# A change to a kernel

A Trainium2 kernel in Tile. Each change is traced through the code before it is run; then its result is given, and at the end why.

## The inputs

From the reference program:

~~~python
kernel_name = 'mk_hybrid_d1_jaxref_r8_591ad9'
~~~

The reference program's inputs, by name, type and shape:

~~~text
L0_attn_a_hidden_states: float32 [8, 512, 128]
L0_attn_a_ln_weight: float32 [128]
L0_attn_a_ln_bias: float32 [128]
L0_attn_a_k_weight: float32 [512, 128]
L0_attn_a_q_weight: float32 [512, 128]
L0_attn_a_bias: float32 [128]
L0_attn_b_w_qkv: float32 [384, 128]
L0_attn_b_w_out: float32 [128, 128]
L0_ffn_gate_w: float32 [128, 8]
L0_ffn_gate_b: float32 [8]
L0_ffn_w1: float32 [8, 128, 512]
L0_ffn_b1: float32 [8, 512]
L0_ffn_w2: float32 [8, 512, 128]
L0_ffn_b2: float32 [8, 128]
L0_ffn_ws1: float32 [128, 512]
L0_ffn_bs1: float32 [512]
L0_ffn_ws2: float32 [512, 128]
L0_ffn_bs2: float32 [128]
~~~

## The kernel

This version passes the check below. Parts that the changes do not touch are left out, as marked.

~~~python
import math
from contextlib import ExitStack
import concourse.bass as bass
import concourse.tile as tile
from concourse import mybir
from concourse.masks import make_identity
from concourse._compat import with_exitstack
F32 = mybir.dt.float32
F32R = mybir.dt.float32r
BF16 = mybir.dt.bfloat16
I32 = mybir.dt.int32
AF = mybir.ActivationFunctionType
ALU = mybir.AluOpType
AX = mybir.AxisListType
PSUM = bass.MemoryType.PSUM
SP = mybir.EngineType.SP
PE = mybir.EngineType.PE
ACT = mybir.EngineType.Activation
DVE = mybir.EngineType.DVE
POOL = mybir.EngineType.Pool
P = 128
NB = 8
T = 4
S = P * T
NT = NB * T
TOK = NB * S
I = 512
IC = I // P
E = 8
HID = 512
HC = HID // P
NH = 16
HD = P // NH
RT = 256
NTILE = 2 * TOK // RT + E - 1
REG = TOK + RT
ROWS = E * REG + (E - 1) * RT
CX = P + 2
# ... lines 39 to 42 left out
B_1 = B_2 + P
NW = B_1 + HC
S_MAX = 1.0 - 1e-06
LN_EPS = 1e-05
LN2_EPS = 1e-12
THREE = ((0, 0), (0, 1), (1, 0))
@with_exitstack
def model_kernel(
    ctx: ExitStack,
    tc: tile.TileContext,
    hidden: bass.AP,
    ln_w: bass.AP,
    ln_b: bass.AP,
    k_w: bass.AP,
    q_w: bass.AP,
    a_bias: bass.AP,
    w_qkv: bass.AP,
    w_out: bass.AP,
    gate_w: bass.AP,
    gate_b: bass.AP,
    w1: bass.AP,
    b1: bass.AP,
    w2: bass.AP,
    b2: bass.AP,
    ws1: bass.AP,
    bs1: bass.AP,
    ws2: bass.AP,
    bs2: bass.AP,
    out: bass.AP,
):
    nc = tc.nc
    const = ctx.enter_context(tc.tile_pool(name="const", bufs=1))
    work = ctx.enter_context(tc.tile_pool(name="work", bufs=2))
    small = ctx.enter_context(tc.tile_pool(name="small", bufs=3))
    ps_mm = ctx.enter_context(tc.tile_pool(name="ps_mm", bufs=3, space=PSUM))
    ps_y = ctx.enter_context(tc.tile_pool(name="ps_y", bufs=2, space=PSUM))
    ps_tr = ctx.enter_context(tc.tile_pool(name="ps_tr", bufs=2, space=PSUM))
# ... lines 80 to 86 stand in the diff
    kw = fixed([P, IC, P], "kw")
    nc.sync.dma_start(out=kw, in_=k_w.rearrange("(p c) d -> p c d", c=IC))
    load_x(1)
    lnw_bc = fixed([P, P], "lnw_bc")
    nc.sync.dma_start(out=lnw_bc, in_=ln_w.partition_broadcast(P))
    lnb_bc = fixed([P, P], "lnb_bc")
    nc.sync.dma_start(out=lnb_bc, in_=ln_b.partition_broadcast(P))
    bias_bc = fixed([P, P], "bias_bc")
    nc.sync.dma_start(out=bias_bc, in_=a_bias.partition_broadcast(P))
    qw = fixed([P, IC, P], "qw")
    nc.sync.dma_start(out=qw, in_=q_w.rearrange("(p c) d -> p c d", c=IC))
    for b in range(2, NB):
        load_x(b)
    gw_sb = fixed([P, E], "gw_sb")
    nc.sync.dma_start(out=gw_sb, in_=gate_w)
    gb_bc = fixed([P, E], "gb_bc")
    nc.sync.dma_start(out=gb_bc, in_=gate_b.partition_broadcast(P))
    b1_rows = fixed([(E + 1) * HC, P], "b1_rows")
    nc.sync.dma_start(out=b1_rows[: E * HC], in_=b1.rearrange("e (c p) -> (e c) p", p=P))
    nc.sync.dma_start(out=b1_rows[E * HC :], in_=bs1.rearrange("(c p) -> c p", p=P))
    ws1_sb = work.tile([P, HID], F32, tag="xn", name="ws1_sb")
    nc.sync.dma_start(out=ws1_sb, in_=ws1)
    ws2_sb = fixed([P, HC, P], "ws2_sb")
    nc.sync.dma_start(out=ws2_sb, in_=ws2.rearrange("(c p) d -> p c d", p=P))
    wr = fixed([P, E, NW], "wr")
    nc.sync.dma_start(out=wr[:, :, :W_2], in_=w1.rearrange("e d f -> d e f"))
    for e in range(E):
        nc.sync.dma_start(
            out=wr[:, e, W_2:B_2].rearrange("p (c d) -> p c d", c=HC),
            in_=w2[e].rearrange("(c p) d -> p c d", p=P),
        )
        nc.sync.dma_start(out=wr[:, e, B_2:B_1], in_=b2[e].partition_broadcast(P))
    bs2_bc = fixed([P, P], "bs2_bc")
    nc.sync.dma_start(out=bs2_bc, in_=bs2.partition_broadcast(P))
    wqkv_rows = fixed([P, 3, P], "wqkv_rows")
    nc.sync.dma_start(out=wqkv_rows, in_=w_qkv.rearrange("(j p) d -> p j d", p=P))
    wout_rows = fixed([P, P], "wout_rows")
    nc.sync.dma_start(out=wout_rows, in_=w_out)
    ident = fixed([P, P], "ident")
    make_identity(nc, ident)
    def constant(value, name, n=1):
        t = fixed([P, n], name)
# ... lines 129 to 135 stand in the diff
        for base, channel, pattern in (first, last):
            nc.gpsimd.affine_select(
                out=t, in_=t, compare_op=ALU.is_ge, fill=0.0, base=base,
                pattern=pattern, channel_multiplier=channel,
            )
    def numbers(shape, pattern, name, base=0, channel=0):
        t = fixed(shape, name)
        nc.gpsimd.iota(
            t, pattern=pattern, base=base, channel_multiplier=channel,
            allow_small_or_imprecise_dtypes=True,
        )
        return t
    before = fixed([P, P], "before", BF16)
    nc.gpsimd.memset(before, 1.0)
    nc.gpsimd.affine_select(
        out=before, in_=before, compare_op=ALU.is_ge, fill=0.0, base=-1,
        pattern=[[1, P]], channel_multiplier=-1,
    )
    ones = fixed([P, P], "ones", BF16)
    nc.gpsimd.memset(ones, 1.0)
    rank = numbers([P, E], [[-1, E]], "rank", base=E)
    expert = numbers([P, E], [[1, E]], "expert")
    region = numbers([P, E], [[REG, E]], "region")
    limits = numbers([P, TOK // RT], [[RT, TOK // RT]], "limits")
    tiles = numbers([P, NTILE], [[1, NTILE]], "tiles")
    tile_row = numbers([P, NTILE], [[RT, NTILE]], "tile_row")
    token2 = numbers([P, NB, T], [[2 * S, NB], [2, T]], "token2", channel=2 * T)
    upto = fixed([P, E, E], "upto")
    nc.gpsimd.memset(upto, 1.0)
    nc.gpsimd.affine_select(
        out=upto, in_=upto, compare_op=ALU.is_ge, fill=0.0, base=0,
        pattern=[[1, E], [-1, E]], channel_multiplier=0,
    )
    mask = fixed([P, NH, HD], "mask")
    nc.gpsimd.memset(mask, 1.0)
    within(mask, (0, 1, [[-HD, NH], [0, HD]]), (HD - 1, -1, [[HD, NH], [0, HD]]))
    own = fixed([P, E], "own")
    nc.gpsimd.memset(own, 1.0)
    within(own, (0, 1, [[-P // E, E]]), (P // E - 1, -1, [[P // E, E]]))
    row0 = numbers([P, 1], [[0, 1]], "row0", channel=PR)
    shift = fixed([P, E], "shift")
    nc.vector.tensor_scalar(shift, expert, float(REG - RT), None, op0=ALU.mult)
    nc.vector.tensor_mul(shift, shift, own)
    pad0 = fixed([P, 1], "pad0")
    nc.vector.tensor_reduce(pad0, shift, AX.X, ALU.add)
    nc.vector.tensor_add(pad0, pad0, row0)
    pad = fixed([P, PR, CX], "pad")
    nc.gpsimd.memset(pad, 0.0)
    to2 = numbers([P, PR], [[2, PR]], "to2", base=2 * (TOK + P * PR), channel=2 * PR)
    nc.vector.tensor_copy(pad[:, :, P], to2)
    xs = [nc.dram_tensor(f"xs{i}", [ROWS, CX], F32).ap() for i in range(2)]
    ys = [nc.dram_tensor(f"ys{i}", [YROWS, P], F32).ap() for i in range(2)]
    for i in range(2):
        nc.sync.dma_start(
            out=xs[i][E * REG :].rearrange("(p r) c -> p r c", r=PR),
            in_=pad[: (E - 1) * RT // PR],
        )
    nc.vector.tensor_scalar_add(pad[:, :, P], to2, float(-2 * P * PR))
    def transposes(sources, name):
        n = sources[0].shape[0]
        pt = ps_tr.tile([P, S], F32, tag="tr", name=f"tr_{name}")
        for j, src in enumerate(sources):
            nc.tensor.transpose(pt[:, j * P : j * P + n], src, ident[:n, :n])
        return pt[:, : (len(sources) - 1) * P + n]
# ... lines 200 to 310 stand in the diff
            for c in range(IC):
                nc.tensor.matmul(
# ... lines 313 to 328 stand in the diff
    gw_hl = fixed([P, 2, E], "gw_hl", F32R)
    ws1_hl = fixed([P, 2, HID], "ws1_hl", F32R)
    def lay_out():
        parts(gw_hl, gw_sb)
        parts(ws1_hl, ws1_sb)
        nc.vector.tensor_copy(b1T, transposes([b1_rows], "b1"))
        nc.vector.tensor_copy(
            wr[:, :, B_1:], b1T[:, : E * HC].rearrange("p (e c) -> p e c", c=HC)
        )
        nc.gpsimd.tensor_add(
            wr[:, :, B_2:B_1], wr[:, :, B_2:B_1], bs2_bc[:, None, :].to_broadcast([P, E, P])
        )
        nc.scalar.copy(
            wqkvT.rearrange("p j d -> p (j d)"),
            transposes([wqkv_rows[:, j] for j in range(3)], "wqkv"),
        )
        nc.vector.tensor_copy(woutT, transposes([wout_rows], "wout"))
    mid = ctx.enter_context(tc.tile_pool(name="mid", bufs=2))
    tops = fixed([P, 2, NT], "tops")
    probs = fixed([P, 2, NT], "probs")
    count = fixed([P, E], "count", BF16)
    x_hl = {}
    def scatter(group, dst, rows, src):
        i = nc.gpsimd.indirect_dma_start(
            out=dst[:], out_offset=bass.IndirectOffsetOnAxis(ap=rows, axis=0),
            in_=src, in_offset=None,
# ... lines 355 to 394 stand in the diff
            )
        first_largest(0)
        nc.vector.scalar_tensor_tensor(
            lg, in0=oh[:, 0], scalar=-3e38, in1=lg, op0=ALU.mult, op1=ALU.add
        )
        first_largest(1)
        both = small.tile(full, BF16, tag="both", name=f"both_{name}")
# ... lines 402 to 410 stand in the diff
        )
# ... lines 412 to 432 stand in the diff
        hT = mid.tile([P, HC, S], F32, tag="hTs", name=f"hTs_{name}")
        for c in range(HC):
            h_ps = ps_mm.tile([P, S], F32, tag="mm", name=f"hs_{name}_{c}")
            for n, (i, j) in enumerate(THREE):
                nc.tensor.matmul(
                    h_ps, lhsT=ws1_hl[:, i, c * P : (c + 1) * P], rhs=hl[:, j],
# ... lines 439 to 445 stand in the diff
                nc.tensor.matmul(
# ... lines 447 to 453 stand in the diff
        c_ps = ps_one.tile([P, E], F32, tag="one", name=f"c_{layer}")
        nc.tensor.matmul(c_ps, lhsT=ones, rhs=count, start=True, stop=True)
        cnt = fresh([P, E], "cnt")
        nc.vector.tensor_copy(cnt, c_ps)
        pads = fresh([P, E], "pads")
        nc.vector.tensor_mul(pads, cnt, own)
        pad1 = fresh([P, 1], "pad1")
        nc.vector.tensor_reduce(pad1, pads, AX.X, ALU.add)
        pad_row = fresh([P, 1], "pad_row", I32)
        nc.vector.tensor_add(pad_row, pad1, pad0)
        scatter(f"to_experts{layer}", xs[layer], pad_row, pad.rearrange("p r c -> p (r c)"))
        M = TOK // RT
        over = fresh([P, E, M], "over")
        nc.vector.tensor_tensor(
            over, cnt[:, :, None].to_broadcast([P, E, M]),
            limits[:, None, :].to_broadcast([P, E, M]), ALU.is_gt,
        )
        nt = fresh([P, E], "nt")
        nc.vector.tensor_reduce(nt, over, AX.X, ALU.add)
        ends = fresh([P, E, E], "ends")
        nc.vector.tensor_mul(ends, upto, nt[:, None, :].to_broadcast([P, E, E]))
        end = fresh([P, E], "end")
        nc.vector.tensor_reduce(end, ends, AX.X, ALU.add)
        full = [P, NTILE, E]
        past = fresh(full, "past")
        nc.vector.tensor_tensor(
            past, tiles[:, :, None].to_broadcast(full), end[:, None, :].to_broadcast(full),
            ALU.is_ge,
        )
        of = fresh([P, NTILE], "of")
        nc.vector.tensor_reduce(of, past, AX.X, ALU.add)
        nc.vector.tensor_mul(past, past, nt[:, None, :].to_broadcast(full))
        begin = fresh([P, NTILE], "begin")
        nc.vector.tensor_reduce(begin, past, AX.X, ALU.add)
        where = fresh([P, 2, NTILE], "where", I32)
        nc.vector.tensor_scalar_min(where[:, 0], of, float(E - 1))
        r = fresh([P, NTILE], "r")
        nc.vector.scalar_tensor_tensor(
            r, in0=of, scalar=float(REG), in1=tile_row, op0=ALU.mult, op1=ALU.add
        )
        nc.vector.scalar_tensor_tensor(
            where[:, 1], in0=begin, scalar=float(-RT), in1=r, op0=ALU.mult, op1=ALU.add
        )
        return of, where
    def routed(layer, of, where, ring):
        def fetch(i):
            why = "computed on the chip, in range for any counts"
            r = nc.values_load(
                where[0:1, 1, i : i + 1], engines=[SP], min_val=0, max_val=ROWS - RT,
                skip_runtime_bounds_check_because=why,
            )
            e = nc.values_load(
                where[0:1, 0, i : i + 1], engines=[SP], min_val=0, max_val=E - 1,
                skip_runtime_bounds_check_because=why,
            )
            xt = ring.tile([P, 2, CX], F32, tag="xt", name=f"xt_{layer}_{i}", bufs=5)
            nc.sync.dma_start(
                out=xt, in_=xs[layer][bass.ds(r, RT)].rearrange("(p j) c -> p j c", j=2)
            )
            ws = ring.tile([P, NW], F32, tag="ws", name=f"ws_{layer}_{i}", bufs=5)
            nc.sync.dma_start(out=ws, in_=wr[:, bass.ds(e, 1)].rearrange("p a n -> p (a n)"))
            return xt, ws
        def output_part(i, j, xt, ws, hT, y_ps, y):
            for c in range(HC):
                nc.tensor.matmul(
                    y_ps[:, j], lhsT=hT[:, c, j * P : (j + 1) * P],
                    rhs=ws[:, W_2 + c * P : W_2 + (c + 1) * P],
                    start=(c == 0), stop=(c == HC - 1),
                )
        def send(i, j, ws, y_ps, y, to):
            nc.vector.tensor_add(y[:, j], y_ps[:, j], ws[:, B_2:B_1])
            scatter(f"to_tokens{layer}", ys[layer], to[:, j : j + 1], y[:, j])
        def hidden_part(i, m, w_hl, hl):
            h_ps = ps_mm.tile([P, 2, RT], F32, tag="mm", name=f"h_{layer}_{i}_{m}")
            for q in range(2):
                c = 2 * m + q
                for n, (a, v) in enumerate(THREE):
                    nc.tensor.matmul(
                        h_ps[:, q], lhsT=w_hl[:, a, c * P : (c + 1) * P], rhs=hl[:, v],
                        start=(n == 0), stop=(n == 2),
                    )
            return h_ps
# ... lines 536 to 542 stand in the diff
        def split(i):
            w_hl[i] = ring.tile([P, 2, HID], F32R, tag="w_hl", name=f"w_hl_{layer}_{i}")
            parts(w_hl[i], fetched[i][1][:, :W_2])
        def turned(i):
            xt = fetched[i][0]
            return transposes([xt[:, j, :P] for j in range(2)], f"t{layer}_{i}")
        def turn(i, pt):
            t_hl[i] = ring.tile([P, 2, RT], F32R, tag="t_hl", name=f"t_hl_{layer}_{i}")
            parts(t_hl[i], pt)
        with tc.manual_schedule(engines={PE, ACT, DVE}):
            turn(0, turned(0))
            split(0)
            for i in range(NTILE + 1):
                p = i - 1
                if i + AHEAD < NTILE:
                    fetched[i + AHEAD] = fetch(i + AHEAD)
                if i < NTILE:
                    hT[i] = ring.tile([P, HC, RT], F32, tag="hT", name=f"hT_{layer}_{i}")
                    h0 = hidden_part(i, 0, w_hl[i], t_hl[i])
                if i + 1 < NTILE:
                    pt = turned(i + 1)
                if p >= 0:
                    xt, ws = fetched[p]
                    y_ps = ps_y.tile([P, 2, P], F32, tag="y", name=f"y_{layer}_{p}")
                    y = ring.tile([P, 2, P], F32, tag="yo", name=f"yo_{layer}_{p}", bufs=3)
                    to = ring.tile([P, 2], I32, tag="to", name=f"to_{layer}_{p}", bufs=3)
                    output_part(p, 0, xt, ws, hT[p], y_ps, y)
                if i < NTILE:
                    h1 = hidden_part(i, 1, w_hl[i], t_hl[i])
                if p >= 0:
                    output_part(p, 1, xt, ws, hT[p], y_ps, y)
                if i < NTILE:
                    gelu(i, 0, h0, fetched[i][1], hT[i])
                if p >= 0:
                    nc.vector.scalar_tensor_tensor(
                        to, in0=xt[:, :, P + 1], scalar=of[:, p : p + 1], in1=xt[:, :, P],
                        op0=ALU.not_equal, op1=ALU.add,
                    )
                if i + 1 < NTILE:
                    turn(i + 1, pt)
                    split(i + 1)
                if p >= 0:
                    send(p, 0, ws, y_ps, y, to)
                if i < NTILE:
                    gelu(i, 1, h1, fetched[i][1], hT[i])
                if p >= 0:
# ... lines 589 to 595 stand in the diff
    def fetch_y(layer, b, pool):
        y = pool.tile([P, T, 2, P], F32, tag="y2", name=f"y2_{layer}_{b}", bufs=3)
        nc.sync.dma_start(
            out=y,
            in_=ys[layer][2 * S * b : 2 * S * (b + 1)].rearrange(
                "(p t k) d -> p t k d", t=T, k=2
            ),
        )
        return y
    def combine(layer, b, y):
        for t in range(T):
            i = b * T + t
            for k in range(2):
                nc.vector.scalar_tensor_tensor(
# ... lines 610 to 632 stand in the diff
        for m in range(T // 2):
            kv_ps = ps_mm.tile([P, 2, 2 * P], F32, tag="mm", name=f"kv_ps_{b}_{m}")
            for r in range(2):
                t = 2 * m + r
                nc.tensor.matmul(
                    kv_ps[:, r], lhsT=xnT[:, t * P : (t + 1) * P],
                    rhs=wqkvT[:, 1:3].rearrange("p j d -> p (j d)"), start=True, stop=True,
# ... lines 640 to 645 stand in the diff
                m_ps, lhsT=kf[:, t], rhs=vv[:, t], start=(t == 0), stop=(t == T - 1)
            )
        kvx = pool.tile([P, P + NH], F32, tag="kvx", name=f"kvx_{b}")
        nc.vector.tensor_mul(kvx[:, :P], m_ps[:, :P], mask2)
# ... lines 650 to 655 stand in the diff
            for r in range(2):
                t = 2 * m + r
                nc.tensor.matmul(
                    n_ps[:, r, : P + NH], lhsT=qf[:, t * P : (t + 1) * P], rhs=kvx,
                    start=True, stop=True,
                )
            den = small.tile([P, 2, NH], F32, tag="den", name=f"den_{b}_{m}")
            nc.vector.tensor_scalar_max(den, n_ps[:, :, P : P + NH], 1e-06)
            nc.vector.reciprocal(den, den)
            for r in range(2):
                nc.vector.tensor_mul(
                    ao[:, 2 * m + r].rearrange("p (h e) -> p h e", e=HD),
# ... lines 668 to 715 stand in the diff
        softmax()
        for b in range(NB):
            combine(1, b, fetch_y(1, b, opool))
            nc.sync.dma_start(out=out[b].rearrange("(p t) d -> p t d", t=T), in_=x[b])
_INS = [
    "L0_attn_a_hidden_states",
    "L0_attn_a_ln_weight",
    "L0_attn_a_ln_bias",
    "L0_attn_a_k_weight",
    "L0_attn_a_q_weight",
    "L0_attn_a_bias",
    "L0_attn_b_w_qkv",
    "L0_attn_b_w_out",
    "L0_ffn_gate_w",
    "L0_ffn_gate_b",
    "L0_ffn_w1",
    "L0_ffn_b1",
    "L0_ffn_w2",
    "L0_ffn_b2",
    "L0_ffn_ws1",
    "L0_ffn_bs1",
    "L0_ffn_ws2",
    "L0_ffn_bs2",
]
_OUTS = [((8, 512, 128), "float32")]
def kernel(**inputs):
    import numpy as _np
    import concourse.bacc as _bacc
    import concourse.tile as _tile
    from concourse import mybir as _mybir
    from concourse.bass_utils import run_bass_kernel_spmd as _run
    nc = _bacc.Bacc("TRN2", target_bir_lowering=False, num_devices=1)
    arrays, args = {}, []
    for name in _INS:
        a = _np.ascontiguousarray(inputs[name])
        arrays[f"in_{name}_dram"] = a
        args.append(
            nc.dram_tensor(
                f"in_{name}_dram", a.shape, _mybir.dt.from_np(a.dtype), kind="ExternalInput"
            ).ap()
        )
    for i, (shape, dtype) in enumerate(_OUTS):
        dt = _mybir.dt.from_np(_np.dtype(dtype))
        args.append(nc.dram_tensor(f"out_{i}_dram", shape, dt, kind="ExternalOutput").ap())
    with _tile.TileContext(nc) as tc:
        model_kernel(tc, *args)
    r = _run(nc, [arrays], core_ids=[0])
    return r.results[0]["out_0_dram"]
~~~

## The check

Each version is built for the chip and then run in the instruction-level simulator with its race detector on. The run must end, and the outputs must be finite and agree with the reference within bounds. A version can fail by a data race, a semaphore race, a deadlock, NaN or inf, wrong values, a read of memory that it has not written, or a refusal by the build. The simulator fills memory that was never written with NaN and refuses most reads of bytes that still belong to an earlier tile. Tile gives a tile its slot at its first write; tiles of one tag take their slots in the order in which the code first writes them, while other ready work may be reordered; a deadlock over slots is found when the kernel is built.

## Change 1, to the kernel above

~~~diff
--- before.py
+++ after.py
@@ -80,7 +80,8 @@
     ps_one = ctx.enter_context(tc.tile_pool(name="ps_one", bufs=1, space=PSUM))
     def fixed(shape, name, dt=F32):
         return const.tile(shape, dt, tag=name, name=name)
-    x = [fixed([P, T, P], f"x{b}") for b in range(NB)]
+    pairs = [fixed([P, 2, T, P], f"x{g}") for g in range(NB // 2)]
+    x = [pairs[b // 2][:, b % 2] for b in range(NB)]
     def load_x(b):
         nc.sync.dma_start(out=x[b], in_=hidden[b].rearrange("(p t) d -> p t d", t=T))
     load_x(0)
@@ -129,7 +130,9 @@
         nc.gpsimd.memset(t, value)
         return t
     one = constant(1.0, "one")
-    half = constant(-0.5, "half", T)
+    half = constant(-0.5, "half", 2 * T)
+    zero = constant(0.0, "zero")
+    scrap = fixed([P, 1], "scrap")
     alpha = (2.0 / math.pi) ** 1.125
     sq_bias = constant(alpha * math.pi / 4.0, "sq_bias")
     def within(t, first, last):
@@ -200,111 +203,119 @@
     def parts(dst, src):
         nc.scalar.copy(dst[:, 0], src)
         nc.vector.tensor_sub(dst[:, 1], src, dst[:, 0].bitcast(F32))
-    def inverse_root(r, src, floor, name):
+    def inverse_root(r, src, floor=None):
         if floor is not None:
             nc.vector.tensor_scalar_max(r, src, floor)
             src = r
         nc.gpsimd.tensor_tensor(r, src, half[:, : r.shape[-1]], op=ALU.pow)
+    def column(what, name, n=T):
+        return small.tile([P, n], F32, tag=f"{what}{n}", name=f"{what}_{name}")
+    def stats(srcs, name):
+        n = len(srcs)
+        st = small.tile([P, n, 6], F32, tag=f"bnst{n}", name=f"st_{name}")
+        mv = small.tile([P, n, 2], F32, tag=f"mv{n}", name=f"mv_{name}")
+        for i, src in enumerate(srcs):
+            nc.vector.bn_stats(st[:, i], src)
+        for i in range(n):
+            nc.vector.bn_aggr(mv[:, i], st[:, i])
+        return mv
+    def inverse_std(mv, name):
+        r = column("rstd", name, mv.shape[1])
+        nc.vector.tensor_scalar_add(r, mv[:, :, 1], LN_EPS)
+        inverse_root(r, r)
         return r
-    def stats(xb, name):
-        st = small.tile([P, T, 6], F32, tag="bnst", name=f"st_{name}")
-        mv = small.tile([P, T, 2], F32, tag="mv", name=f"mv_{name}")
-        for t in range(T):
-            nc.vector.bn_stats(st[:, t], xb[:, t])
-            nc.vector.bn_aggr(mv[:, t], st[:, t])
-        return mv
-    def column(what, name):
-        return small.tile([P, T], F32, tag=what, name=f"{what}_{name}")
-    def layer_norm(dst, xb, name):
-        mv = stats(xb, name)
-        r = column("rstd", name)
-        nc.vector.tensor_scalar_add(r, mv[:, :, 1], LN_EPS)
-        inverse_root(r, r, None, name)
-        for t in range(T):
-            nc.vector.tensor_scalar(
-                dst[:, t], xb[:, t], mv[:, t, 0:1], r[:, t : t + 1],
-                op0=ALU.subtract, op1=ALU.mult,
-            )
-    last = []
-    def in_turn(*args, **kwargs):
-        if not last:
-            last.append(nc.scalar.activation(*args, **kwargs))
-            return
-        with tc.issue_after(last[-1].ins):
-            last.append(nc.scalar.activation(*args, **kwargs))
+    def normalise(engine, dsts, srcs, mv, r):
+        for i, (dst, src) in enumerate(zip(dsts, srcs)):
+            engine.tensor_scalar(
+                dst, src, mv[:, i, 0:1], r[:, i : i + 1], op0=ALU.subtract, op1=ALU.mult
+            )
+    def tokens(t, blocks):
+        return [t[:, j, i] for j in range(len(blocks)) for i in range(T)]
     kT = fixed([P, IC, P], "kT")
     def keys():
-        ksq = work.tile([P, IC, P], F32, tag="sq", name="ksq")
+        ksq = spool.tile([P, IC, P], F32, tag="sq", name="ksq", bufs=1)
         nc.scalar.activation(ksq, kw, AF.Square)
         kss = column("ss", "k")
         nc.vector.tensor_reduce(kss, ksq, AX.X, ALU.add)
-        rk = inverse_root(column("rn", "k"), kss, 1e-24, "k")
+        rk = column("rn", "k")
+        inverse_root(rk, kss, 1e-24)
+        yield
         for c in range(IC):
             nc.vector.tensor_scalar_mul(kw[:, c], kw[:, c], rk[:, c : c + 1])
         nc.vector.tensor_copy(
             kT.rearrange("p c i -> p (c i)"), transposes([kw[:, c] for c in range(IC)], "k")
         )
-    def queries(b):
-        mean = column("mean", f"q{b}")
-        nc.vector.tensor_reduce(mean, x[b], AX.X, ALU.add)
-        nc.vector.tensor_scalar_mul(mean, mean, -1.0 / P)
-        q = work.tile([P, T, P], F32, tag="q", name=f"q_{b}")
-        for t in range(T):
-            nc.vector.tensor_scalar_add(q[:, t], x[b][:, t], mean[:, t : t + 1])
-        mv = stats(q, f"q{b}")
-        r = column("rstd", f"q{b}")
+        yield
+    def queries(g):
+        n = 2 * T
+        wide = [P, 2, T, P]
+        name = f"q{g}"
+        q = spool.tile(wide, F32, tag="q", name=f"q_{g}", bufs=2)
+        nc.vector.tensor_sub(q, pairs[g], pairs[g][:, :, :, 0:1].to_broadcast(wide))
+        rows = tokens(q, range(2))
+        mv = stats(rows, name)
+        r = column("rstd", name, n)
         nc.vector.tensor_scalar(
             r, mv[:, :, 1], LN2_EPS, LN2_EPS * LN_EPS, op0=ALU.mult, op1=ALU.add
         )
         nc.vector.tensor_add(r, r, mv[:, :, 1])
-        inverse_root(r, r, None, f"q{b}")
-        for t in range(T):
-            nc.vector.tensor_scalar(
-                q[:, t], q[:, t], mv[:, t, 0:1], r[:, t : t + 1],
-                op0=ALU.subtract, op1=ALU.mult,
-            )
-        wide = [P, T, P]
-        nc.gpsimd.tensor_mul(q, q, lnw_bc[:, None, :].to_broadcast(wide))
-        nc.gpsimd.tensor_add(q, q, lnb_bc[:, None, :].to_broadcast(wide))
-        sq = work.tile(wide, F32, tag="sq", name=f"sqq_{b}")
-        ss = column("ss", f"q{b}")
-        for t in range(T):
+        inverse_root(r, r)
+        nc.vector.tensor_add(
+            pairs[g], pairs[g], bias_bc[:, None, None, :].to_broadcast(wide)
+        )
+        yield
+        normalise(nc.gpsimd, rows, rows, mv, r)
+        nc.gpsimd.tensor_mul(q, q, lnw_bc[:, None, None, :].to_broadcast(wide))
+        nc.gpsimd.tensor_add(q, q, lnb_bc[:, None, None, :].to_broadcast(wide))
+        yield
+        sq = spool.tile([P, P], F32, tag="sq1", name=f"sqq_{g}", bufs=1)
+        ss = column("ss", name, n)
+        for i, row in enumerate(rows):
             nc.vector.scalar_tensor_tensor(
-                sq[:, t], in0=q[:, t], scalar=1.0, in1=q[:, t], op0=ALU.mult, op1=ALU.mult,
-                accum_out=ss[:, t : t + 1],
-            )
-        rq = inverse_root(column("rn", f"q{b}"), ss, 1e-24, f"q{b}")
-        for t in range(T):
-            nc.vector.tensor_scalar_mul(q[:, t], q[:, t], rq[:, t : t + 1])
-        nc.gpsimd.tensor_add(x[b], x[b], bias_bc[:, None, :].to_broadcast(wide))
-        qT = work.tile([P, S], F32, tag="qT", name=f"qT_{b}")
-        nc.scalar.copy(qT, transposes([q[:, t] for t in range(T)], f"q{b}"))
-        return qT
-    def scores(pool, b, qT):
-        u = pool.tile([P, IC, S], F32, tag="u", name=f"u_{b}")
-        for c in range(IC):
-            s_ps = ps_mm.tile([P, S], F32, tag="mm", name=f"s_{b}_{c}")
-            nc.tensor.matmul(s_ps, lhsT=kT[:, c], rhs=qT, start=True, stop=True)
-            nc.vector.tensor_scalar(
-                u[:, c], s_ps, -S_MAX, S_MAX, op0=ALU.max, op1=ALU.min
-            )
-        return u
-    def weights(pool, blocks, us):
-        vs = [pool.tile([P, IC, S], F32, tag="v", name=f"v_{b}") for b in blocks]
-        for u, v in zip(us, vs):
-            in_turn(v, u, AF.Ln, bias=one, scale=1.0)
-            in_turn(u, u, AF.Ln, bias=one, scale=-1.0)
-            nc.vector.tensor_sub(u, v, u)
-        for u, v in zip(us, vs):
-            in_turn(u, u, AF.Tanh, scale=0.25)
-            in_turn(u, u, AF.Arctan)
-            in_turn(v, u, AF.Square, bias=sq_bias, scale=alpha)
-            in_turn(v, v, AF.Square)
-            in_turn(v, v, AF.Square)
+                sq, in0=row, scalar=1.0, in1=row, op0=ALU.mult, op1=ALU.mult,
+                accum_out=ss[:, i : i + 1],
+            )
+        rq = column("rn", name, n)
+        inverse_root(rq, ss, 1e-24)
+        yield
+        nc.vector.tensor_mul(
+            q.rearrange("p j t d -> p (j t) d"), q.rearrange("p j t d -> p (j t) d"),
+            rq[:, :, None].to_broadcast([P, n, P]),
+        )
+        qT = spool.tile([P, 2, S], F32, tag="qT", name=f"qT_{g}", bufs=1)
+        for j in range(2):
+            nc.scalar.copy(qT[:, j], transposes(rows[j * T : (j + 1) * T], f"q{g}_{j}"))
+        yield
+        for j in range(2):
+            b = 2 * g + j
+            us[b] = spool.tile([P, IC, S], F32, tag="u", name=f"u_{b}", bufs=3)
+            for c in range(IC):
+                s_ps = ps_mm.tile([P, S], F32, tag="mm", name=f"s_{b}_{c}")
+                nc.tensor.matmul(s_ps, lhsT=kT[:, c], rhs=qT[:, j], start=True, stop=True)
+                nc.vector.tensor_scalar(
+                    us[b][:, c], s_ps, -S_MAX, S_MAX, op0=ALU.max, op1=ALU.min
+                )
+            yield
+    us = {}
+    def logs(b):
+        v = spool.tile([P, IC, S], F32, tag="v", name=f"v_{b}", bufs=2)
+        nc.scalar.activation(v, us[b], AF.Ln, bias=one, scale=1.0)
+        nc.scalar.activation(us[b], us[b], AF.Ln, bias=one, scale=-1.0)
+        return v
+    def log_ratio(b, v):
+        nc.vector.tensor_sub(us[b], v, us[b])
+    def angle(b):
+        nc.scalar.activation(us[b], us[b], AF.Tanh, scale=0.25)
+        nc.scalar.activation(us[b], us[b], AF.Arctan)
+    def power(b, v, i):
+        if i == 0:
+            nc.scalar.activation(v, us[b], AF.Square, bias=sq_bias, scale=alpha)
+        elif i < 3:
+            nc.scalar.activation(v, v, AF.Square)
+        else:
             nc.vector.scalar_tensor_tensor(
-                v, in0=u, scalar=math.pi / 4.0, in1=v, op0=ALU.add, op1=ALU.mult
-            )
-        return vs
+                v, in0=us[b], scalar=math.pi / 4.0, in1=v, op0=ALU.add, op1=ALU.mult
+            )
     def mixed(b, v):
         x_ps = ps_y.tile([P, T, P], F32, tag="y", name=f"xps_{b}")
         for t in range(T):
@@ -313,16 +324,21 @@
                     x_ps[:, t], lhsT=v[:, c, t * P : (t + 1) * P], rhs=qw[:, c],
                     start=(c == 0), stop=(c == IC - 1),
                 )
-        sq = work.tile([P, T, P], F32, tag="sq", name=f"sqx_{b}")
+        yield
+        sq = spool.tile([P, T, P], F32, tag="sq", name=f"sqx_{b}", bufs=1)
         nc.scalar.activation(sq, x_ps, AF.Square)
+        yield
         ss = column("ss", f"x{b}")
         nc.vector.tensor_reduce(ss, sq, AX.X, ALU.add)
-        rx = inverse_root(column("rn", f"x{b}"), ss, 1e-24, f"x{b}")
+        rx = column("rn", f"x{b}")
+        inverse_root(rx, ss, 1e-24)
+        yield
         for t in range(T):
             nc.vector.scalar_tensor_tensor(
                 x[b][:, t], in0=x_ps[:, t], scalar=rx[:, t : t + 1], in1=x[b][:, t],
                 op0=ALU.mult, op1=ALU.add,
             )
+        yield
     b1T = fixed([P, (E + 1) * HC], "b1T")
     wqkvT = fixed([P, 3, P], "wqkvT")
     woutT = fixed([P, P], "woutT")
@@ -355,40 +371,51 @@
         ).ins
         tc.declare_no_dep(i, group=group, reason="each row is written once")
         tc.add_to_no_dep_group(group, i)
-    def dispatch(layer, b):
-        name = f"{layer}_{b}"
-        if b == 0:
+    def dispatch(layer, g):
+        name = f"{layer}_{g}"
+        n = 2 * T
+        if g == 0:
             nc.vector.memset(count, 0.0)
-        xn = mid.tile([P, T, CX], F32, tag="xn", name=f"xn_{name}", bufs=3)
-        layer_norm(xn[:, :, :P], x[b], name)
+        srcs = tokens(pairs[g], range(2))
+        mv = stats(srcs, name)
+        r = inverse_std(mv, name)
+        yield
+        xn = mid.tile([P, n, CX], F32, tag="xn", name=f"xn_{name}", bufs=2)
+        dsts = [xn[:, i, :P] for i in range(n)]
+        normalise(nc.gpsimd, dsts, srcs, mv, r)
         nc.gpsimd.tensor_scalar(
-            xn[:, :, P], token2[:, b], 1.0, None, op0=ALU.mult,
-        )
-        pt = transposes([xn[:, t, :P] for t in range(T)], name)
-        hl = mid.tile([P, 2, S], F32R, tag="hl", name=f"hl_{name}", bufs=4)
-        parts(hl, pt)
-        x_hl[b] = hl
-        full = [P, T, E]
-        ps = ps_one.tile([P, 3, T * E], F32, tag="one", name=f"one_{name}")
-        lg_ps = ps[:, :2].rearrange("p a n -> p (a n)").rearrange("p (t n) -> p t n", t=T)
-        for t in range(T):
+            xn[:, :, P], token2[:, 2 * g : 2 * g + 2].rearrange("p j t -> p (j t)"),
+            1.0, None, op0=ALU.mult,
+        )
+        yield
+        for j in range(2):
+            b = 2 * g + j
+            x_hl[b] = mid.tile([P, 2, S], F32R, tag="hl", name=f"hl_{layer}_{b}", bufs=4)
+            parts(x_hl[b], transposes(dsts[j * T : (j + 1) * T], f"{layer}_{b}"))
+            yield
+        full = [P, n, E]
+        ps = ps_one.tile([P, 3, n * E], F32, tag="one", name=f"one_{name}")
+        lg_ps = ps[:, :2].rearrange("p a n -> p (a n)").rearrange("p (t n) -> p t n", t=n)
+        for t in range(n):
             for i in range(2):
                 nc.tensor.matmul(
-                    lg_ps[:, t], lhsT=hl[:, i, t * P : (t + 1) * P],
+                    lg_ps[:, t],
+                    lhsT=x_hl[2 * g + t // T][:, i, t % T * P : (t % T + 1) * P],
                     rhs=gw_hl.rearrange("p a e -> p (a e)"), start=(i == 0), stop=(i == 1),
                 )
+        yield
         lg = small.tile(full, F32, tag="lg", name=f"lg_{name}")
         nc.vector.tensor_add(lg, lg_ps[:, :, :E], gb_bc[:, None, :].to_broadcast(full))
         nc.vector.tensor_add(lg, lg, lg_ps[:, :, E:])
-        oh = small.tile([P, 2, T, E], F32, tag="oh", name=f"oh_{name}")
+        oh = small.tile([P, 2, n, E], F32, tag="oh", name=f"oh_{name}")
         def first_largest(k):
-            top = tops[:, k, b * T : (b + 1) * T]
+            top = tops[:, k, g * n : (g + 1) * n]
             nc.vector.tensor_reduce(top, lg, AX.X, ALU.max)
             nc.vector.tensor_tensor(
                 oh[:, k], lg, top[:, :, None].to_broadcast(full), ALU.is_equal
             )
             nc.vector.tensor_mul(oh[:, k], oh[:, k], rank[:, None, :].to_broadcast(full))
-            best = column("best", f"{name}_{k}")
+            best = column("best", f"{name}_{k}", n)
             nc.vector.tensor_reduce(best, oh[:, k], AX.X, ALU.max)
             nc.vector.tensor_tensor(
                 oh[:, k], oh[:, k], best[:, :, None].to_broadcast(full), ALU.is_equal
@@ -402,9 +429,9 @@
         nc.vector.tensor_add(both, oh[:, 0], oh[:, 1])
         pre = small.tile(full, BF16, tag="pre", name=f"pre_{name}")
         nc.vector.tensor_copy(pre[:, 0], count)
-        for t in range(T - 1):
+        for t in range(n - 1):
             nc.vector.tensor_add(pre[:, t + 1], pre[:, t], both[:, t])
-        nc.vector.tensor_add(count, pre[:, T - 1], both[:, T - 1])
+        nc.vector.tensor_add(count, pre[:, n - 1], both[:, n - 1])
         place = ps[:, 2]
         nc.tensor.matmul(
             place, lhsT=before, rhs=both.rearrange("p t e -> p (t e)"), start=True, stop=False
@@ -412,21 +439,25 @@
         nc.tensor.matmul(
             place, lhsT=ones, rhs=pre.rearrange("p t e -> p (t e)"), start=False, stop=True
         )
+        first = small.tile(full, F32, tag="first", name=f"first_{name}")
+        nc.vector.tensor_mul(first, oh[:, 0], expert[:, None, :].to_broadcast(full))
+        nc.vector.tensor_reduce(xn[:, :, P + 1], first, AX.X, ALU.add)
+        yield
         row = small.tile(full, F32, tag="row", name=f"row_{name}")
         nc.vector.tensor_add(
-            row, place.rearrange("p (t e) -> p t e", t=T),
+            row, place.rearrange("p (t e) -> p t e", t=n),
             region[:, None, :].to_broadcast(full),
         )
-        sel = small.tile([P, 2, T, E], F32, tag="sel", name=f"sel_{name}")
-        nc.vector.tensor_mul(sel, oh, row[:, None].to_broadcast([P, 2, T, E]))
-        rows = small.tile([P, 2, T], I32, tag="rows", name=f"rows_{name}")
+        sel = small.tile([P, 2, n, E], F32, tag="sel", name=f"sel_{name}")
+        nc.vector.tensor_mul(sel, oh, row[:, None].to_broadcast([P, 2, n, E]))
+        rows = small.tile([P, 2, n], I32, tag="rows", name=f"rows_{name}")
         with nc.allow_low_precision(reason="whole numbers, one of them not zero"):
             nc.vector.tensor_reduce(rows, sel, AX.X, ALU.add)
-        nc.vector.tensor_mul(row, oh[:, 0], expert[:, None, :].to_broadcast(full))
-        nc.vector.tensor_reduce(xn[:, :, P + 1], row, AX.X, ALU.add)
-        for t in range(T):
+        yield
+        for t in range(n):
             for k in range(2):
                 scatter(f"to_experts{layer}", xs[layer], rows[:, k, t : t + 1], xn[:, t])
+        yield
     def shared(layer, b):
         name = f"{layer}_{b}"
         hl = x_hl[b]
@@ -439,7 +470,8 @@
                     start=(n == 0), stop=(n == 2),
                 )
             i = E * HC + c
-            in_turn(hT[:, c], h_ps, AF.Gelu, bias=b1T[:, i : i + 1])
+            nc.scalar.activation(hT[:, c], h_ps, AF.Gelu, bias=b1T[:, i : i + 1])
+            yield
         y_ps = ps_y.tile([P, T, P], F32, tag="y", name=f"ysh_{name}")
         for t in range(T):
             for c in range(HC):
@@ -447,7 +479,10 @@
                     y_ps[:, t], lhsT=hT[:, c, t * P : (t + 1) * P], rhs=ws2_sb[:, c],
                     start=(c == 0), stop=(c == HC - 1),
                 )
+            if t % 2:
+                yield
         nc.vector.tensor_add(x[b], y_ps, x[b])
+        yield
     def table(layer):
         def fresh(shape, what, dt=F32):
             return small.tile(shape, dt, tag=what, name=f"{what}_{layer}", bufs=1)
@@ -536,7 +571,7 @@
         def gelu(i, m, h_ps, ws, hT):
             for q in range(2):
                 c = 2 * m + q
-                in_turn(hT[:, c], h_ps[:, q], AF.Gelu, bias=ws[:, B_1 + c : B_1 + c + 1])
+                nc.scalar.activation(hT[:, c], h_ps[:, q], AF.Gelu, bias=ws[:, B_1 + c : B_1 + c + 1])
         AHEAD = 3
         fetched = {i: fetch(i) for i in range(AHEAD)}
         w_hl, t_hl, hT = {}, {}, {}
@@ -589,7 +624,7 @@
                     send(p, 1, ws, y_ps, y, to)
     def softmax():
         nc.vector.tensor_sub(probs[:, 1], tops[:, 1], tops[:, 0])
-        in_turn(probs[:, 1], probs[:, 1], AF.Exp)
+        nc.scalar.activation(probs[:, 1], probs[:, 1], AF.Exp)
         nc.vector.tensor_scalar_add(probs[:, 0], probs[:, 1], 1.0)
         nc.vector.reciprocal(probs[:, 0], probs[:, 0])
         nc.vector.tensor_mul(probs[:, 1], probs[:, 1], probs[:, 0])
@@ -610,23 +645,33 @@
                     x[b][:, t], in0=y[:, t, k], scalar=probs[:, k, i : i + 1], in1=x[b][:, t],
                     op0=ALU.mult, op1=ALU.add,
                 )
+    mask2 = mask.rearrange("p h e -> p (h e)")
     def feature_map(pool, dst, src, name):
-        neg = pool.tile(list(src.shape), F32, tag=f"neg{name[0]}", name=f"neg_{name}")
-        nc.vector.tensor_scalar_min(neg, src, 0.0)
-        in_turn(neg, neg, AF.Exp)
+        shape = list(src.shape)
+        e = pool.tile(shape, F32, tag=f"e{name[0]}", name=f"e_{name}")
+        nc.scalar.activation(e, src, AF.Exp)
+        r = pool.tile(shape, F32, tag=f"r{name[0]}", name=f"r_{name}")
+        nc.scalar.activation(r, src, AF.Relu)
         nc.vector.scalar_tensor_tensor(
-            dst, in0=src, scalar=0.0, in1=neg, op0=ALU.max, op1=ALU.add
-        )
-    mask2 = mask.rearrange("p h e -> p (h e)")
+            dst, in0=e, scalar=1.0, in1=r, op0=ALU.min, op1=ALU.add
+        )
     def linear_attention(b, pool):
-        xn = work.tile([P, T, P], F32, tag="q", name=f"xn3_{b}")
-        layer_norm(xn, x[b], f"c{b}")
-        xnT = work.tile([P, S], F32, tag="qT", name=f"xnT_{b}")
-        nc.scalar.copy(xnT, transposes([xn[:, t] for t in range(T)], f"c{b}"))
+        srcs = [x[b][:, t] for t in range(T)]
+        mv = stats(srcs, f"c{b}")
+        r = inverse_std(mv, f"c{b}")
+        yield
+        xn = pool.tile([P, T, P], F32, tag="xn3", name=f"xn3_{b}")
+        dsts = [xn[:, t] for t in range(T)]
+        normalise(nc.gpsimd, dsts, srcs, mv, r)
+        yield
+        xnT = pool.tile([P, S], F32, tag="xnT", name=f"xnT_{b}")
+        nc.scalar.copy(xnT, transposes(dsts, f"c{b}"))
+        yield
         q_ps = ps_mm.tile([P, S], F32, tag="mm", name=f"q_ps_{b}")
         nc.tensor.matmul(q_ps, lhsT=wqkvT[:, 0], rhs=xnT, start=True, stop=True)
         qf = pool.tile([P, S], F32, tag="qf", name=f"qf_{b}")
         feature_map(pool, qf, q_ps, f"q_{b}")
+        yield
         kf = pool.tile([P, T, P], F32, tag="kf", name=f"kf_{b}")
         vv = pool.tile([P, T, P + 1], F32, tag="vv", name=f"vv_{b}")
         nc.gpsimd.memset(vv[:, :, P : P + 1], 1.0)
@@ -640,6 +685,7 @@
                 )
             feature_map(pool, kf[:, 2 * m : 2 * m + 2], kv_ps[:, :, :P], f"k_{b}_{m}")
             nc.scalar.copy(vv[:, 2 * m : 2 * m + 2, :P], kv_ps[:, :, P:])
+            yield
         m_ps = ps_one.tile([P, P + 1], F32, tag="one", name=f"m_ps_{b}")
         for t in range(T):
             nc.tensor.matmul(
@@ -650,6 +696,7 @@
         ksum = small.tile([P, 1], F32, tag="ksum", name=f"ksum_{b}")
         nc.vector.tensor_copy(ksum, m_ps[:, P : P + 1])
         nc.vector.tensor_scalar_mul(kvx[:, P:], mask[:, :, 0], ksum)
+        yield
         ao = pool.tile([P, T, P], F32, tag="ao", name=f"ao_{b}")
         for m in range(T // 2):
             n_ps = ps_y.tile([P, 2, 2 * P], F32, tag="y", name=f"n_ps_{b}_{m}")
@@ -668,48 +715,143 @@
                     n_ps[:, r, :P].rearrange("p (h e) -> p h e", e=HD),
                     den[:, r, :, None].to_broadcast([P, NH, HD]),
                 )
+        yield
         aoT = pool.tile([P, S], F32, tag="aoT", name=f"aoT_{b}")
         nc.scalar.copy(aoT, transposes([ao[:, t] for t in range(T)], f"ao_{b}"))
+        yield
         y_ps = ps_y.tile([P, T, P], F32, tag="y", name=f"yc_{b}")
         for t in range(T):
             nc.tensor.matmul(
                 y_ps[:, t], lhsT=aoT[:, t * P : (t + 1) * P], rhs=woutT, start=True, stop=True
             )
         nc.vector.tensor_add(x[b], y_ps, x[b])
-    GB = 2
-    groups = [list(range(g, g + GB)) for g in range(0, NB, GB)]
-    with tc.tile_pool(name="spool", bufs=3) as spool:
-        keys()
-        us = {b: scores(spool, b, queries(b)) for b in groups[0]}
+        yield
+    def step(gen, n=1):
+        for _ in range(n):
+            next(gen, None)
+    G = NB // 2
+    with tc.tile_pool(name="spool", bufs=3) as spool, tc.manual_schedule(engines={PE, ACT, DVE}):
+        k, q = keys(), queries(0)
+        step(q)
+        step(k)
+        step(q)
+        step(k)
+        step(q, 4)
         lay_out()
-        for g, blocks in enumerate(groups):
-            vs = weights(spool, blocks, [us[b] for b in blocks])
-            if g + 1 < len(groups):
-                us = {b: scores(spool, b, queries(b)) for b in groups[g + 1]}
-            for b, v in zip(blocks, vs):
-                mixed(b, v)
-                dispatch(0, b)
-            if g >= 1:
-                for b in groups[g - 1]:
-                    shared(0, b)
-    where = table(0)
-    for b in groups[-1]:
-        shared(0, b)
+        d, sh = None, []
+        for g in range(G):
+            a, b = 2 * g, 2 * g + 1
+            va = logs(a)
+            if d:
+                step(d, 4)
+            log_ratio(a, va)
+            vb = logs(b)
+            if d:
+                step(d, 2)
+            for s in sh:
+                step(s, 2)
+            log_ratio(b, vb)
+            nc.scalar.activation(scrap, zero, AF.Arctan)
+            angle(a)
+            q = queries(g + 1) if g + 1 < G else iter(())
+            step(q)
+            power(a, va, 0)
+            power(a, va, 1)
+            power(a, va, 2)
+            step(q)
+            if d:
+                step(d)
+            power(a, va, 3)
+            ma, mb = mixed(a, va), mixed(b, vb)
+            step(ma)
+            angle(b)
+            step(q)
+            power(b, vb, 0)
+            step(ma)
+            power(b, vb, 1)
+            step(q)
+            power(b, vb, 2)
+            step(ma)
+            step(q, 2)
+            step(ma)
+            power(b, vb, 3)
+            step(mb)
+            sh = [shared(0, 2 * g - 2), shared(0, 2 * g - 1)] if g else []
+            for s in sh:
+                step(s, 4)
+            for s in sh:
+                step(s)
+            step(mb, 3)
+            for s in sh:
+                step(s)
+            if d:
+                step(d)
+            d = dispatch(0, g)
+            step(d)
+        step(d, 8)
+        for s in sh:
+            step(s, 2)
+        where = table(0)
+        for b in range(NB - 2, NB):
+            s = shared(0, b)
+            step(s, 8)
     with tc.tile_pool(name="ring0", bufs=2) as ring:
         routed(0, *where, ring)
-    with tc.tile_pool(name="apool", bufs=2) as apool:
+    with tc.tile_pool(name="apool", bufs=2) as apool, tc.manual_schedule(engines={PE, ACT, DVE}):
         softmax()
-        for g, blocks in enumerate(groups):
-            for b in blocks:
-                combine(0, b, fetch_y(0, b, apool))
-                linear_attention(b, apool)
-                dispatch(1, b)
-            if g >= 1:
-                for b in groups[g - 1]:
-                    shared(1, b)
-    where = table(1)
-    for b in groups[-1]:
-        shared(1, b)
+        ys2 = [fetch_y(0, b, apool) for b in range(2)]
+        la = []
+        for b in range(2):
+            combine(0, b, ys2[b])
+            la.append(linear_attention(b, apool))
+            step(la[b], 3)
+        d, sh = iter(()), [iter(())] * 2
+        for g in range(G):
+            A, B = la
+            step(A, 3)
+            step(d)
+            step(B, 3)
+            for s in sh:
+                step(s, 2)
+            step(A)
+            step(d, 2)
+            step(B)
+            step(d)
+            step(A)
+            for s in sh:
+                step(s, 2)
+            sh = [shared(1, b) for b in (2 * g - 4, 2 * g - 3)] if g >= 2 else [iter(())] * 2
+            step(d)
+            step(B)
+            step(sh[0], 2)
+            step(d)
+            step(A)
+            step(sh[0], 2)
+            step(B)
+            if g + 1 < G:
+                ys2 = [fetch_y(0, b, apool) for b in (2 * g + 2, 2 * g + 3)]
+            step(A)
+            step(B)
+            step(sh[1], 2)
+            if g + 1 < G:
+                for j in range(2):
+                    b = 2 * g + 2 + j
+                    combine(0, b, ys2[j])
+                    la[j] = linear_attention(b, apool)
+                    step(la[j])
+                for j in range(2):
+                    step(la[j], 2)
+            step(sh[1], 2)
+            step(d)
+            d = dispatch(1, g)
+            step(d)
+        for s in sh:
+            step(s, 4)
+        step(d, 8)
+        where = table(1)
+        for b in range(NB - 4, NB):
+            s = shared(1, b)
+            step(s, 8)
     with tc.tile_pool(name="ring1", bufs=2) as ring:
         routed(1, *where, ring)
     with tc.tile_pool(name="opool", bufs=2) as opool:
~~~

### Trace

1. The diff, hunk by hunk.
 - `x` becomes slices of four `pairs` tiles [P,2,T,P]. `half` widens to 8 columns; `zero` and `scrap` are new.
 - Helpers change: `inverse_root` returns nothing, tags carry their width (`ss8`, `mv8`), and `normalise` can run on gpsimd.
 - `queries(g)` covers a pair of blocks. It uses spool tags `q` (2), `sq1` (1), `qT` (1) and `u` (3). `logs` uses `v` (2), and `mixed` and `keys` use `sq` (1).
 - `dispatch(layer, g)` handles 8 token columns: `xn` has 2 slots, PSUM `one` is [P,3,64], and `first` is new.
 - `shared`, `mixed` and `linear_attention` become generators. `in_turn` is removed. `feature_map` uses Exp and Relu.
 - The two drivers step the generators inside `tc.manual_schedule(engines={PE, ACT, DVE})`.

2. Names. Every printed `in_turn` caller is replaced. `inverse_root` results are no longer used as values: `rk`, `rq` and `rx` are created first, then filled. `us = {}` is set before any `queries` step runs. `zero` is written by memset before `scrap` is computed from it. These close.

3. Maths of `queries`. Subtracting element 0 instead of the mean leaves the variance and the centred value unchanged, since `mv` is taken from the shifted `q`. The bias is added to `pairs[g]` after the subtraction has read it and before `mixed` adds to it. `feature_map` now computes min(exp(s),1)+relu(s), equal to exp(min(s,0))+max(s,0). Values agree.

4. PSUM shape in `dispatch`. `ps` is 3·64·4 = 768 bytes, inside one 2 KiB bank. `lg_ps` is 128 columns seen as 8×16, and `place` is the last 64. The Trainium skill's PSUM page says `first_mm` clears bits over the bank but not data. Each logit group finishes before the next `start=True`, so the sums survive. Banks used: 3+2+2+1 = 8, as before.

5. SBUF. spool is now 2+8+0.5+4+24+16 = 54.5 KiB. The old spool took 48 KiB, plus 12 KiB of work tags that are gone. apool gains `e`, `r`, `xn3` and `xnT`, reaching about 54 KiB. No total can be formed with lines left out.

6. Slots of `u` and `v` in the layer 0 loop. At g=0, `u_0` and `u_1` are live and `u_2` takes the third slot. `u_3` needs the slot of `u_0`, whose last reader is `power(a, va, 3)`, issued before `step(q, 2)`. At g=1, `u_4` takes the slot of `u_1`, freed by the earlier `power(b, vb, 3)`. The next `v` waits for the matmuls of `mixed(a)`, issued long before. No cycle.

7. Does tag `y` of `ps_y` (2 slots) cycle in layer 0? Take g=1. `mixed(a)` completes its four stages. `step(mb)` then holds one slot with `xps_3`. The fifth steps of the two shared generators write `ysh_0_0` and `ysh_0_1`. The latter waits on PE for `xps_3`, released by `step(mb, 3)`. Those ACT and DVE instructions come after nothing that needs the blocked matmul, so they proceed. The next `y` tile comes only after `for s in sh: step(s, 2)` near the start of g=2 has issued both `tensor_add`s. This closes.

8. Dispatch stages in layer 0: 1 at the end of the loop body, then 2 to 5, 6 to 7, and 8. `one` is held from stage 5 to stage 7 with no other `one` tile between. Four `hl` slots cover two pairs. The shared add to `x[b]` follows the dispatch read of it. After the loop, `step(d, 8)`, then the shared pair ends with `step(s, 2)`. Closed.

9. Stage counts for layer 1. `shared` yields after each of four gelus (1–4), after t=1 (5), after t=3 (6), and after `nc.vector.tensor_add(x[b], y_ps, x[b])` (7). `linear_attention` yields: stats 1, normalise 2, xnT 3, q 4, kv 5 and 6, m_ps 7, n_ps and `ao` 8, aoT 9, output 10.

10. Tag `one` in layer 1. `m_ps` for A and B (stage 7) are both consumed before `step(d)` reaches dispatch stage 5. Dispatch stage 7 comes before the next iteration's `m_ps`. No conflict.

11. Tag `y` in layer 1, g=0 and g=1: `sh` holds empty iterators. A8 and B8 write `n_ps` tiles, each consumed on DVE within its own stage; A10 and B10 write `yc`. Two slots suffice.

12. g=2: `sh = [shared(1, 0), shared(1, 1)]` is set after A8. `sh[0]` gets 2+2 steps and `sh[1]` gets 2+2, so both stop after stage 4. No `ysh` tile exists yet, and B8, A10 and B10 run freely.

13. g=3: after A4–6 and B4–6, `for s in sh: step(s, 2)` takes both generators to stages 5 and 6. `ysh_1_0` and `ysh_1_1` are written, filling both slots of `y`. Their adds are stage 7, not yet issued. Next come A7, d 3–4, B7, d 5, and then `step(A)` is A8 for b=6: `n_ps = ps_y.tile([P, 2, 2 * P], F32, tag="y", ...)`. Is a slot free? Only after one of the adds `tensor_add(x[b], y_ps, x[b])`. Those are issued by the `for s in sh: step(s, 2)` following A8.

14. Could DVE perform the add earlier? The block is under `manual_schedule` with DVE named, so DVE keeps code order there. A8 places `tensor_scalar_max(den, n_ps[...])`, `reciprocal` and the `ao` multiplies ahead of the add. `den` reads `n_ps_6_0`, whose PE matmul needs the slot. The chain is: n_ps matmul → release of `ysh_1_0` → DVE add → (DVE order) `den` → n_ps matmul. It is closed, with no dependence on data. In step 7 the release was ahead of any dependent DVE work; here it is behind.

15. Remaining places. Stage 8 of dispatch is reached each iteration in layer 1 (2, 3–4, 5, 6, 7, 8). `y2` has three slots, and its older tiles are combined before the refetch. The tail's `step(s, 8)` completes each shared. gpsimd `tensor_scalar` takes SBUF operands only, as PSUM is barred there. Nothing there fails earlier.

16. Weighing. The slot cycle of steps 13 and 14 is certain if the named engines keep code order, and it is met while the kernel is built, before any value can be wrong. The residual doubt is whether manual order allows a DVE instruction to move past another. The forecast is a deadlock over the `y` slots at layer 1, g=3.

Verdict before the run: it deadlocks (chance of passing: 8 in 100).

### Result

The version deadlocked.

~~~text
DeadlockException: Deadlock detected!
Tile n_ps_6_0_5357 (needed by I-5358, InstMatmult from kernel.py::705) is waiting for a slot of tag 'y' of pool 'ps_y' (bufs=2); all of that tag's slots are held by ysh_1_0_5269, ysh_1_1_5286.
If the tiles on a line above must be live at the same time, raise bufs= for their tag or give some of them another tag.
  line 902, in kernel: with _tile.TileContext(nc) as tc:
~~~

## Trying a fix

Steps 13 and 14 found this fault. The message's n_ps_6_0_5357 is the A8 tile for b=6, needed by I-5358; ysh_1_0_5269 and ysh_1_1_5286 hold both `y` slots. Their stage 7 adds must be issued before A8, so the first shared pass needs three steps.

~~~diff
--- before.py
+++ after.py
@@ -813,5 +813,5 @@
             step(B, 3)
             for s in sh:
-                step(s, 2)
+                step(s, 3)
             step(A)
             step(d, 2)
~~~

At g=3 both shared generators go from stage 4 through 7, so both `ysh` tiles are read before `n_ps_6_0`; the later pass finds them exhausted. The new pair stops at stage 4 and ends in the tail, where `y`, `hl` and `one` recount without a cycle. The patch adds no tile and no space. The remaining risk is a fault in the later code that the deadlock hid, such as a race, which seems less likely than a pass. Chance of passing: 87 in 100.

The patched version passed the check.

The run confirms that stepping both generators through stage 7 before A8 clears the cycle and that nothing it hid fails the check; the patched version was not run on a chip. The patch cures the fault. It moves both adds ahead of A8 on DVE at g=3, and it leaves the later `step(s, 2)` loop issuing nothing there. The sentence before the run that both adds must be issued before A8 is too strict. By the printed code one add ahead of A8 frees one slot, and `n_ps_6_0` and `n_ps_6_1` can use that slot in turn, since each is read within A8; that smaller change was not run. A third `y` slot alone is no alternative, as `3+2+2+1` banks are already in use.

## Why change 1 failed

The deciding rule is that a slot returns only after its tile's last reader, and that reader must not stand, in a kept engine order, behind work that needs the slot. It comes from the message together with the printed order. Before the change, `shared` was a plain function: its add followed its own matmuls directly, so no other `y` tile was written in code between a `ysh` tile and its reader.

On a chip. The build stops while the instructions are being ordered, so no program exists and nothing reaches a chip.

The trace in hindsight. The forecast of a deadlock was right. Steps 13 and 14 decided it: they name the waiting tile, both holders and the DVE order that closes the chain. The recounts of steps 4, 5 and 9 hold: 768 bytes for `ps`, 54.5 KiB for spool, seven stages in `shared` and ten in `linear_attention`. Step 5 gives no full SBUF total because lines are left out; the patched version, which has the same tiles, settles that the space suffices. The result also bears on the doubt in step 16: DVE order was kept in the manual block. Step 7's layer 0 order stands unchanged in the patched version.

To carry over. When generators are interleaved under a manual engine order, count for each PSUM tag the tiles written and not yet read out at every pause. Where the count has reached `bufs`, check that a read that frees a slot stands, on its engine, before any work that waits for the next tile of that tag, directly or through the kept order of another engine.
